# A change to a kernel

A Trainium2 kernel in Tile for eight cores. Each change is traced through the code before it is run; then its result is given, and at the end why.

## The inputs

From the reference program:

~~~python
kernel_name = 'mk_prb_d1_jaxref_r8_2b400a'
_drawn_inputs = setup_float32
def setup_float32(seed: int=0):
    np.random.seed(seed)
    _w = jnp.asarray
    def _L0_attn_setup():
        import jax, jax.numpy as jnp
        import numpy as np
        B, S, D, H, F = (4, 1024, 128, 16, 64)
        DK = D // H
        EPS = 1e-06
        def _heads(x, W, b):
            y = jnp.einsum('bsd,de->bse', x, W) + b
            return y.reshape(x.shape[0], x.shape[1], H, DK).transpose(0, 2, 1, 3)
        key = jax.random.key(0)
        ks = jax.random.split(key, 6)
        scale = 1.0 / np.sqrt(D)
        x = jax.random.normal(ks[0], (B, S, D), dtype=jnp.float32)
        Wq = jax.random.normal(ks[1], (D, D), dtype=jnp.float32) * scale
        Wk = jax.random.normal(ks[2], (D, D), dtype=jnp.float32) * scale
        Wv = jax.random.normal(ks[3], (D, D), dtype=jnp.float32) * scale
        Wo = jax.random.normal(ks[4], (D, D), dtype=jnp.float32) * scale
        rw = jax.random.normal(ks[5], (H, DK, F), dtype=jnp.float32) / np.sqrt(DK)
        zb = jnp.zeros((D,), dtype=jnp.float32)
        return {'x': x, 'Wq': Wq, 'bq': zb, 'Wk': Wk, 'bk': zb, 'Wv': Wv, 'bv': zb, 'Wo': Wo, 'bo': zb, 'rw': rw}
    _L0_attn_in = _L0_attn_setup()
    def _L0_ffn_setup():
        import jax, jax.numpy as jnp
        import numpy as np
        E, H, I = (8, 128, 512)
        B, S = (4, 256)
        key = jax.random.key(0)
        k0, k1, k2, k3 = jax.random.split(key, 4)
        s = 0.02
        return {'hidden_states': jax.random.normal(k0, (B, S, H), dtype=jnp.float32), 'w1': jax.random.normal(k1, (E, H, I), dtype=jnp.float32) * s, 'b1': jnp.zeros((E, I), dtype=jnp.float32), 'w2': jax.random.normal(k2, (E, I, H), dtype=jnp.float32) * s, 'b2': jnp.zeros((E, H), dtype=jnp.float32), 'wr': jax.random.normal(k3, (H, E), dtype=jnp.float32) * s, 'br': jnp.zeros((E,), dtype=jnp.float32)}
    _L0_ffn_in = _L0_ffn_setup()
    _d = {'L0_attn_x': _L0_attn_in['x'], 'L0_attn_Wq': _L0_attn_in['Wq'], 'L0_attn_bq': _L0_attn_in['bq'], 'L0_attn_Wk': _L0_attn_in['Wk'], 'L0_attn_bk': _L0_attn_in['bk'], 'L0_attn_Wv': _L0_attn_in['Wv'], 'L0_attn_bv': _L0_attn_in['bv'], 'L0_attn_Wo': _L0_attn_in['Wo'], 'L0_attn_bo': _L0_attn_in['bo'], 'L0_attn_rw': _L0_attn_in['rw'], 'L0_ffn_w1': _L0_ffn_in['w1'], 'L0_ffn_b1': _L0_ffn_in['b1'], 'L0_ffn_w2': _L0_ffn_in['w2'], 'L0_ffn_b2': _L0_ffn_in['b2'], 'L0_ffn_wr': _L0_ffn_in['wr'], 'L0_ffn_br': _L0_ffn_in['br']}
    _x0 = _d['L0_attn_x']
    _d['L0_attn_x'] = jax.random.normal(jax.random.fold_in(jax.random.key(0), 1), (16, 256, 128), dtype=_x0.dtype)
    del _x0
    return _d
def setup_float32(seed=0):
    import zlib
    import numpy as np
    out = dict(_drawn_inputs(seed))
    spreads = {'L0_attn_bq': (0.0, 0.8),
     'L0_attn_bk': (0.0, 0.8),
     'L0_attn_bv': (0.0, 0.1),
     'L0_attn_bo': (0.0, 0.1),
     'L0_ffn_b1': (0.0, 0.636),
     'L0_ffn_b2': (0.0, 0.1),
     'L0_ffn_br': (0.0, 0.1)}
    factors = {}
    for name, (base, spread) in spreads.items():
        noise = np.random.default_rng([zlib.crc32(name.encode()), seed]).standard_normal(out[name].shape)
        drawn = base * np.exp(spread * noise) if base else spread * noise
        out[name] = jnp.asarray(drawn.astype(out[name].dtype))
    for name, factor in factors.items():
        out[name] = (out[name] * factor).astype(out[name].dtype)
    return out
def setup_inputs():
    return {k: jnp.asarray(v).astype(jnp.bfloat16) for k, v in setup_float32(0).items()}
~~~

## The kernel

This version passes the check below.

~~~python
import concourse.bass as bass
import concourse.tile as tile
from concourse import mybir
from concourse.libnrt import ArmIdentity, get_dma_mask_from_physical
F32 = mybir.dt.float32
F16 = mybir.dt.float16
BF = mybir.dt.bfloat16
I32 = mybir.dt.int32
U16 = mybir.dt.uint16
ACTF = mybir.ActivationFunctionType
OP = mybir.AluOpType
AX = mybir.AxisListType
PE, ACT, DVE = mybir.EngineType.PE, mybir.EngineType.Activation, mybir.EngineType.DVE
POOL, SP = mybir.EngineType.Pool, mybir.EngineType.SP
EPS = 1e-6
def input_shard_spec():
    return {"L0_attn_x": (("core_a", "core_b", "hbm"), None, None)}
def kernel(tc, ins, outs):
    nc = tc.nc
    x = ins["L0_attn_x"]
    out = outs[0]
    phys_of = {ArmIdentity(k, n=128).logical: ArmIdentity(k, n=128).pa for k in range(128)}
    with (
        tc.tile_pool(name="w", bufs=1) as wp,
        tc.tile_pool(name="ps", bufs=8, space=bass.MemoryType.PSUM) as pp,
    ):
        def sb(shape, dt, name):
            return wp.tile(shape, dt, name=name)
        def mm(shape=(128, 512), dt=F32, name="mm"):
            return pp.tile(list(shape), dt, name=name, tag="mm")
        order = tc.manual_schedule(engines={PE, ACT, DVE, POOL, SP})
        order.__enter__()
        xs = sb([128, 4, 128], BF, "xs")
        wr = sb([128, 8], BF, "wr")
        rwl = sb([128, 64], BF, "rwl")
        brb = sb([128, 8], BF, "brb")
        bqk = sb([128, 2], BF, "bqk")
        bvb = sb([128, 128], BF, "bvb")
        b1p = sb([128, 512], BF, "b1p")
        b2z = sb([128, 4, 128], BF, "b2z")
        MT = sb([128, 128], BF, "MT")
        ones = sb([128, 128], BF, "ones")
        epst = sb([128, 1], F32, "epst")
        dum = sb([128, 2], F32, "dum")
        nc.vector.memset(epst[:], 1e-5)
        nc.scalar.activation(out=dum[:, 0:1], in_=epst[:], func=ACTF.Sqrt)
        nc.vector.memset(ones[:], 1.0)
        nc.vector.memset(b1p[:], 0.0)
        nc.vector.memset(b2z[:], 0.0)
        MG = sb([128, 128], BF, "MG")
        nc.gpsimd.memset(MG[:], 0.0)
        nc.gpsimd.memset(MG[:, 32:33], 1.0)
        w1 = sb([128, 8, 512], BF, "w1")
        w2 = sb([128, 8, 512], BF, "w2")
        W = {k: sb([128, 128], BF, k) for k in ("Wk", "Wq", "Wv", "Wo")}
        def ldw(k):
            nc.sync.dma_start(out=W[k][:], in_=ins["L0_attn_" + k][:, :])
        nc.sync.dma_start(out=xs[:].rearrange("p (b j) d -> p b (j d)", b=2), in_=x.rearrange("b (p j) d -> p b (j d)", p=128))
        def bcast(k, n):
            return ins[k].rearrange("(o d) -> o d", o=1).to_broadcast([128, n])
        def up_w(a, b):
            nc.sync.dma_start(out=w1[:, a:b, :], in_=ins["L0_ffn_w1"][a:b].rearrange("e k i -> k e i"))
        with nc.allow_non_contiguous_dma(reason="bias columns"):
            nc.sync.dma_start(out=wr[:], in_=ins["L0_ffn_wr"][:, :])
            nc.sync.dma_start(out=brb[:], in_=bcast("L0_ffn_br", 8))
            ldw("Wk")
            up_w(0, 2)
            nc.sync.dma_start(out=rwl[:], in_=ins["L0_attn_rw"].rearrange("h k f -> (h k) f"))
            nc.sync.dma_start(out=bqk[:, 1:2], in_=ins["L0_attn_bk"].rearrange("(p o) -> p o", o=1))
            ldw("Wq")
            nc.sync.dma_start(out=bqk[:, 0:1], in_=ins["L0_attn_bq"].rearrange("(p o) -> p o", o=1))
        up_w(2, 4)
        ldw("Wv")
        nc.sync.dma_start(out=b1p[0:8, :], in_=ins["L0_ffn_b1"][:, :])
        up_w(4, 6)
        nc.sync.dma_start(out=b1p[32:40, :], in_=ins["L0_ffn_b1"][:, :])
        nc.sync.dma_start(out=bvb[:], in_=bcast("L0_attn_bv", 128))
        up_w(6, 8)
        ldw("Wo")
        for g in range(2):
            nc.sync.dma_start(out=w2[:, g * 4:g * 4 + 4, :].rearrange("p e (c d) -> p e c d", c=4), in_=ins["L0_ffn_w2"][g * 4:g * 4 + 4].rearrange("e (p c) d -> p e c d", p=128))
        for c in range(4):
            nc.sync.dma_start(out=b2z[8 * c:8 * c + 8, c, :], in_=ins["L0_ffn_b2"][:, :])
        nc.sync.dma_start(out=b2z[32:33, :, :], in_=ins["L0_attn_bo"].rearrange("(o c d) -> o c d", o=1, c=1).to_broadcast([1, 4, 128]))
        w1v = w1[:].rearrange("k e (p c) -> k e c p", c=4)
        w2v = w2[:].rearrange("p e (c d) -> p e c d", c=4)
        b1v = b1p[:].rearrange("k (p c) -> k c p", c=4)
        ltp = sb([128, 4, 128], BF, "ltp")
        nc.vector.memset(ltp[:], 0.0)
        mean = sb([128, 128], BF, "mean")
        nc.vector.memset(mean[:], 1.0 / 128)
        epsm = sb([128, 128], BF, "epsm")
        nc.vector.memset(epsm[:], EPS)
        vaug = sb([128, 4, 16, 9], BF, "vaug")
        nc.vector.memset(vaug[:].rearrange("p c h d -> p (c h) d")[:, :, 8:9], 1.0)
        ident = sb([128, 128], BF, "ident")
        nc.gpsimd.memset(ident[:], 1.0)
        nc.gpsimd.affine_select(out=ident[:], in_=ident[:], pattern=[[-1, 128]], compare_op=OP.is_equal, fill=0.0, base=0, channel_multiplier=1)
        ec = sb([128, 2, 8], F32, "ec")
        nc.gpsimd.iota(ec[:], pattern=[[1, 2], [1, 8]], base=0, channel_multiplier=0, allow_small_or_imprecise_dtypes=True)
        tri = sb([128, 128], BF, "tri")
        nc.gpsimd.memset(tri[:], 1.0)
        nc.gpsimd.affine_select(out=tri[:], in_=tri[:], pattern=[[1, 128]], compare_op=OP.is_gt, fill=0.0, base=0, channel_multiplier=-1)
        hm = sb([128, 16], BF, "hm")
        nc.gpsimd.memset(hm[:], 1.0)
        nc.gpsimd.affine_select(out=hm[:], in_=hm[:], pattern=[[-8, 16]], compare_op=OP.is_ge, fill=0.0, base=0, channel_multiplier=1)
        nc.gpsimd.affine_select(out=hm[:], in_=hm[:], pattern=[[8, 16]], compare_op=OP.is_ge, fill=0.0, base=7, channel_multiplier=-1)
        m2 = sb([128, 2], F32, "m2")
        nc.gpsimd.memset(m2[:], 1.0)
        nc.gpsimd.affine_select(out=m2[:, 0:1], in_=m2[:, 0:1], pattern=[[0, 1]], compare_op=OP.is_gt, fill=0.0, base=64, channel_multiplier=-1)
        nc.gpsimd.affine_select(out=m2[:, 1:2], in_=m2[:, 1:2], pattern=[[0, 1]], compare_op=OP.is_ge, fill=0.0, base=-64, channel_multiplier=1)
        sgn = sb([128, 1], F32, "sgn")
        nc.gpsimd.memset(sgn[:], 1.0)
        nc.gpsimd.affine_select(out=sgn[:], in_=sgn[:], pattern=[[0, 1]], compare_op=OP.is_ge, fill=-1.0, base=31, channel_multiplier=-1)
        cst = sb([128, 2, 8], BF, "cst")
        nc.gpsimd.memset(cst[:], 4.0)
        nc.gpsimd.memset(cst[:, 0, 0:7], 0.0)
        neg = sb([128, 128], BF, "neg")
        nc.gpsimd.memset(neg[:], -1.0)
        sd = sb([1, 2, 3], F32, "sd")
        nc.gpsimd.memset(sd[:, 0, :], 1.0)
        nc.gpsimd.memset(sd[:, 1, :], -1.0)
        vals = sb([1, 22], I32, "vals")
        vf = sb([1, 22], F32, "vf")
        nc.gpsimd.memset(vf[:, 20:21], 1.0)
        nc.gpsimd.memset(vf[:, 21:22], -1.0)
        iot = sb([128, 512], F16, "iot")
        nc.gpsimd.iota(iot[:], pattern=[[1, 512]], base=0, channel_multiplier=0, allow_small_or_imprecise_dtypes=True)
        h4 = sb([128, 4], BF, "h4")
        nc.gpsimd.tensor_tensor(out=h4[:], in0=hm[:, 0:4], in1=hm[:, 4:8], op=OP.add)
        junk = mm()
        def warm(n):
            for _ in range(n):
                nc.tensor.matmul(junk[:, 0:128], lhsT=ones[:], rhs=ones[:], start=True, stop=True)
        warm(18)
        xTp = [mm((128, 256), BF) for _ in range(2)]
        xT = sb([128, 512], BF, "xT")
        for b in range(2):
            for c in range(2):
                nc.tensor.transpose(xTp[b][:, c * 128:(c + 1) * 128], xs[:, 2 * b + c, :], ident[:])
            nc.scalar.activation(out=xT[:, b * 256:(b + 1) * 256], in_=xTp[b][:], func=ACTF.Copy)
        lp = mm((128, 8))
        nc.tensor.matmul(lp[:], lhsT=ones[:], rhs=wr[:], start=True, stop=True)
        lq = mm((128, 4, 8))
        warm(7)
        st = sb([128, 4, 6], F32, "st")
        mv = sb([128, 4, 2], F32, "mv")
        for c in range(4):
            nc.vector.bn_stats(out=st[:, c, :], in_=xs[:, c, :])
        for c in range(4):
            nc.vector.bn_aggr(out=mv[:, c, :], in_=st[:, c, :])
        mw = sb([128, 4, 8], F32, "mw")
        nc.vector.tensor_tensor(out=mw[:], in0=mv[:, :, 0:1].to_broadcast([128, 4, 8]), in1=lp[:].unsqueeze(1).to_broadcast([128, 4, 8]), op=OP.mult)
        sg = sb([128, 4], F32, "sg")
        L = sb([128, 4, 8], F32, "L")
        rstd = sb([128, 4], F32, "rstd")
        nmr = sb([128, 4], F32, "nmr")
        nc.scalar.activation(out=sg[:], in_=mv[:, :, 1], func=ACTF.Sqrt, bias=epst[:, 0:1])
        nc.scalar.activation(out=dum[:, 1:2], in_=epst[:], func=ACTF.Gelu)
        for c in range(4):
            nc.tensor.matmul(lq[:, c, :], lhsT=xT[:, c * 128:(c + 1) * 128], rhs=wr[:], start=True, stop=True)
        nc.vector.tensor_tensor(out=mw[:], in0=lq[:], in1=mw[:], op=OP.subtract)
        nc.vector.tensor_tensor(out=L[:], in0=brb[:].unsqueeze(1).to_broadcast([128, 4, 8]), in1=sg[:].unsqueeze(2).to_broadcast([128, 4, 8]), op=OP.mult)
        nc.vector.reciprocal(out=rstd[:], in_=sg[:])
        xnTp = mm(dt=BF)
        m8 = sb([128, 4, 8], F32, "m8")
        ix = sb([128, 4, 8], U16, "ix")
        M = sb([128, 4, 8], BF, "M")
        nc.vector.tensor_tensor(out=L[:], in0=L[:], in1=mw[:], op=OP.add)
        nc.vector.scalar_tensor_tensor(out=nmr[:], in0=mv[:, :, 0], scalar=-1.0, in1=rstd[:], op0=OP.mult, op1=OP.mult)
        xn = sb([128, 4, 128], BF, "xn")
        for c in (2, 3):
            nc.gpsimd.tensor_scalar(out=xn[:, c, :], in0=xs[:, c, :], scalar1=rstd[:, c:c + 1], scalar2=nmr[:, c:c + 1], op0=OP.mult, op1=OP.add)
        nc.scalar.activation(out=xn[:, 1, :], in_=xs[:, 1, :], func=ACTF.Identity, bias=nmr[:, 1:2], scale=rstd[:, 1:2])
        warm(8)
        warm(3)
        nc.gpsimd.tensor_tensor(out=h4[:], in0=h4[:], in1=hm[:, 8:12], op=OP.add)
        nc.gpsimd.tensor_tensor(out=h4[:], in0=h4[:], in1=hm[:, 12:16], op=OP.add)
        BD = sb([128, 4, 64], BF, "BD")
        nc.gpsimd.tensor_tensor(out=BD[:], in0=rwl[:].unsqueeze(1).to_broadcast([128, 4, 64]), in1=h4[:].unsqueeze(2).to_broadcast([128, 4, 64]), op=OP.mult)
        bd = BD[:].rearrange("p h f -> p (h f)")
        for c in range(4):
            nc.vector.max(out=m8[:, c, :], in_=L[:, c, :])
        for c in range(4):
            nc.vector.max_index(out=ix[:, c, :], in_max=m8[:, c, :], in_values=L[:, c, :])
        nc.vector.tensor_scalar(out=xn[:, 0, :], in0=xs[:, 0, :], scalar1=rstd[:, 0:1], scalar2=nmr[:, 0:1], op0=OP.mult, op1=OP.add)
        nc.vector.tensor_tensor(out=ltp[:].rearrange("p c (a e) -> p c a e", a=4)[:, :, 0:2, 0:8], in0=ix[:, :, 0:1].unsqueeze(3).to_broadcast([128, 4, 2, 8]), in1=ec[:].unsqueeze(1).to_broadcast([128, 4, 2, 8]), op=OP.is_lt)
        nc.vector.tensor_tensor(out=M[:], in0=ix[:, :, 0:1].to_broadcast([128, 4, 8]), in1=ec[:, 0, :].unsqueeze(1).to_broadcast([128, 4, 8]), op=OP.is_equal)
        xnT = sb([128, 512], BF, "xnT")
        g = sb([128, 4], F32, "g")
        nc.vector.tensor_tensor(out=g[:], in0=m8[:, :, 0], in1=m8[:, :, 1], op=OP.subtract)
        nc.vector.tensor_tensor(out=g[:], in0=g[:], in1=rstd[:], op=OP.mult)
        qT = sb([128, 512], BF, "qT")
        kT = sb([128, 512], BF, "kT")
        kp = sb([128, 4, 1024], BF, "kp")
        qp = sb([128, 8, 512], BF, "qp")
        kvb = sb([128, 2, 8, 2, 9], BF, "kvb")
        att = sb([128, 4, 16, 8], BF, "att")
        va = vaug[:].rearrange("p c h d -> p c (h d)")
        def proj(t, wn, i):
            p = mm()
            nc.tensor.matmul(p[:], lhsT=W[wn][:], rhs=xnT[:], start=True, stop=True)
            nc.scalar.activation(out=t[:], in_=p[:], func=ACTF.Identity, bias=bqk[:, i:i + 1])
        def vproj():
            p = mm()
            for c in range(4):
                nc.tensor.matmul(p[:, c * 128:(c + 1) * 128], lhsT=xnT[:, c * 128:(c + 1) * 128], rhs=W["Wv"][:], start=True, stop=True)
            return lambda: nc.vector.tensor_tensor(out=vaug[:, :, :, 0:8], in0=p[:].rearrange("p (c h d) -> p c h d", c=4, d=8), in1=bvb[:].rearrange("p (h d) -> p h d", d=8).unsqueeze(1).to_broadcast([128, 4, 16, 8]), op=OP.add)
        def relu(o, i, act, eps):
            if act:
                nc.scalar.activation(out=o, in_=i, func=ACTF.Relu)
            else:
                nc.vector.tensor_scalar(out=o, in0=i, scalar1=0.0, scalar2=EPS if eps else None, op0=OP.max, op1=OP.add if eps else OP.bypass)
        def kfeat(b, on):
            ps = [mm((128, 2, 256)) for _ in range(4)]
            for c in range(2):
                for r in range(4):
                    t = (2 * b + c) * 128
                    nc.tensor.matmul(ps[r][:, c, :], lhsT=kT[32 * r:32 * r + 32, t:t + 128], rhs=bd[32 * r:32 * r + 32, :], start=True, stop=True, skip_group_check=True)
            assert on in ("dada", "adad")
            kplain.append(on.index("a"))
            return [lambda r=r: relu(kp[:, 2 * b:2 * b + 2, r * 256:(r + 1) * 256], ps[r][:], on[r] == "a", True) for r in range(4)]
        kplain = []
        def qfeat(k, on):
            ps = [mm() for _ in range(4)]
            for r in range(4):
                nc.tensor.matmul(ps[r][:], lhsT=bd[32 * r:32 * r + 32, k * 128:(k + 1) * 128], rhs=qT[32 * r:32 * r + 32, :], start=True, stop=True)
            assert on == "dada"
            return [lambda r=r: relu(qp[:, 2 * r + k, :], ps[r][:], on[r] == "a", True) for r in range(4)]
        def run(fs):
            for f in fs:
                f()
        def kvmat(b):
            kvp = mm((128, 144))
            r = kplain[b]
            for c in (2 * b, 2 * b + 1):
                nc.tensor.matmul(kvp[:].rearrange("p (r d) -> p r d", d=36)[:, r::2, :], lhsT=epsm[:], rhs=va[:, c, :].rearrange("p (r d) -> p r d", d=36)[:, r::2, :], start=(c == 2 * b), stop=False, skip_group_check=True)
            for c in (2 * b, 2 * b + 1):
                for j in range(8):
                    nc.tensor.matmul(kvp[:, j * 18:(j + 1) * 18], lhsT=kp[:, c, j * 128:(j + 1) * 128], rhs=va[:, c, j * 18:(j + 1) * 18], start=False, stop=(j == 7 and c == 2 * b + 1), skip_group_check=True)
            nc.vector.tensor_tensor(out=kvb[:, b], in0=kvp[:].rearrange("p (j t d) -> p j t d", t=2, d=9), in1=m2[:].unsqueeze(1).unsqueeze(3).to_broadcast([128, 8, 2, 9]), op=OP.mult)
        def qkv(b):
            kb = kvb[:, b].rearrange("p j t d -> p (j t d)")
            op_ = mm((128, 2, 144))
            kp4, op4 = kb.rearrange("p (r k d) -> p r k d", k=2, d=18), op_[:].rearrange("p c (r k d) -> p c r k d", k=2, d=18)
            for cc in range(2):
                if cc == 0:
                    nc.tensor.matmul(op4[:, :, 1::2].rearrange("p c r k d -> p c r (k d)"), lhsT=epsm[:], rhs=kp4[:, 1::2].rearrange("p r k d -> p r (k d)").unsqueeze(1).to_broadcast([128, 2, 2, 36]), start=True, stop=False, skip_group_check=True)
                c = 2 * b + cc
                for j in range(8):
                    nc.tensor.matmul(op_[:, cc, j * 18:(j + 1) * 18], lhsT=qp[:, j, c * 128:(c + 1) * 128], rhs=kb[:, j * 18:(j + 1) * 18], start=False, stop=True, skip_group_check=True)
            o4 = op_[:].rearrange("p c (h d) -> p c h d", d=9)
            nc.tensor.matmul(o4[:, :, :, 8], lhsT=epsm[:], rhs=mean[:, 0:32].rearrange("p (c h) -> p c h", c=2), start=False, stop=True, skip_group_check=True)
            rn = sb([128, 2, 16], F32, f"rn{b}")
            return [
                lambda: nc.vector.reciprocal(out=rn[:], in_=o4[:, :, :, 8]),
                lambda: nc.vector.tensor_tensor(out=att[:, 2 * b:2 * b + 2], in0=o4[:, :, :, 0:8], in1=rn[:].unsqueeze(3).to_broadcast([128, 2, 16, 8]), op=OP.mult),
            ]
        def xtr(*cs):
            for c in cs:
                nc.tensor.transpose(xnTp[:, c * 128:(c + 1) * 128], xn[:, c, :], ident[:])
        xtr(2, 0, 3)
        q = mm((128, 64))
        qv = q[:, 0:32].rearrange("p (c e) -> p c e", e=8)
        for c in range(4):
            nc.tensor.matmul(qv, lhsT=ones[:, 0:128], rhs=ltp[:, c, 0:8].unsqueeze(1).to_broadcast([128, 4, 8]), start=(c == 0), stop=False, skip_group_check=True)
        for c in range(3):
            nc.tensor.matmul(qv[:, c + 1:4, :], lhsT=ones[:, 0:128], rhs=M[:, c, :].unsqueeze(1).to_broadcast([128, 3 - c, 8]), start=False, stop=False, skip_group_check=True)
        nc.tensor.matmul(qv, lhsT=tri[:], rhs=M[:], start=False, stop=True, skip_group_check=True)
        xtr(1)
        nc.scalar.activation(out=xnT[:], in_=xnTp[:], func=ACTF.Copy)
        nc.scalar.activation(out=g[:], in_=g[:], func=ACTF.Tanh, scale=0.5)
        tqt = mm((128, 28))
        tq = tqt[:, 0:16].rearrange("p (a b) -> p a b", a=2)
        nc.tensor.matmul(tq, lhsT=ones[:], rhs=cst[:], start=True, stop=False, skip_group_check=True)
        for c in range(4):
            nc.tensor.matmul(tq[:, 0, 0:7], lhsT=ones[:], rhs=ltp[:, c, 1:8], start=False, stop=False, skip_group_check=True)
            nc.tensor.matmul(tq[:, 1, 0:7], lhsT=neg[:], rhs=ltp[:, c, 7:0:-1], start=False, stop=(c == 3), skip_group_check=True)
            nc.tensor.matmul(tqt[:, 16:17], lhsT=ltp[:, c, :], rhs=ones[:, 0:1], start=False, stop=(c == 3), skip_group_check=True)
        mq = sb([128, 4, 8], F32, "mq")
        nc.vector.tensor_tensor(out=mq[:], in0=qv, in1=M[:], op=OP.mult)
        pos = sb([128, 4], F32, "pos")
        nc.vector.tensor_reduce(out=pos[:], in_=mq[:], axis=AX.X, op=OP.add)
        P = sb([128, 4, 512], BF, "P")
        T = sb([1, 2, 8], F32, "T")
        ends = sb([1, 2], I32, "ends")
        z = sb([1, 2, 8], F32, "z")
        zt = sb([1, 2, 8], F32, "zt")
        thr = sb([128, 1], F32, "thr")
        inn, outr = T[:, :, 0:3], T[:, :, 1:4]
        some = sb([1, 2, 3], F32, "some")
        om = sb([1, 2, 3], F32, "om")
        two = sb([1, 2, 3], F32, "two")
        df = sb([1, 2, 3], F32, "df")
        ti = sb([1, 2, 3], F32, "ti")
        vv = lambda k: vf[:, 6 * k:6 * k + 6].rearrange("o (a b) -> o a b", a=2)
        def slots(c):
            nc.vector.tensor_scalar(out=P[:, c, :], in0=iot[:], scalar1=pos[:, c:c + 1], scalar2=None, op0=OP.is_equal)
        nc.vector.tensor_copy(out=T[:], in_=tq[0:1])
        nc.vector.tensor_copy(out=thr[:], in_=tqt[:, 16:17])
        slots(0)
        nc.vector.tensor_tensor(out=some[:], in0=outr, in1=inn, op=OP.is_gt)
        nc.vector.scalar_tensor_tensor(out=df[:], in0=inn, scalar=2.0, in1=outr, op0=OP.mult, op1=OP.subtract)
        slots(1)
        nc.vector.scalar_tensor_tensor(out=two[:], in0=df[:], scalar=0.0, in1=some[:], op0=OP.is_ge, op1=OP.mult)
        nc.gpsimd.tensor_scalar(out=z[:], in0=T[:], scalar1=0.0, scalar2=None, op0=OP.is_equal)
        nc.gpsimd.tensor_tensor(out=vv(2), in0=inn, in1=sd[:], op=OP.mult)
        nc.gpsimd.tensor_scalar(out=om[:], in0=outr, scalar1=1.0, scalar2=None, op0=OP.max)
        nc.scalar.activation(out=zt[:], in_=z[:], func=ACTF.Copy, scale=1000.0)
        nc.gpsimd.tensor_tensor(out=zt[:], in0=zt[:], in1=T[:], op=OP.add)
        nc.gpsimd.tensor_tensor(out=ti[:], in0=two[:], in1=inn, op=OP.mult)
        nc.gpsimd.tensor_scalar(out=vv(1), in0=two[:], scalar1=1.0, scalar2=None, op0=OP.add)
        nc.gpsimd.tensor_tensor(out=vv(0), in0=om[:], in1=ti[:], op=OP.subtract)
        slots(2)
        nc.vector.tensor_reduce(out=vf[:, 18:20], in_=zt[:], axis=AX.X, op=OP.min)
        slots(3)
        with nc.allow_low_precision(reason="a count of at most 7"):
            nc.vector.tensor_reduce(out=ends[:], in_=z[:], axis=AX.X, op=OP.add)
        nc.gpsimd.tensor_copy(out=vals[:], in_=vf[:])
        oh = sb([128, 512], BF, "oh")
        nc.vector.tensor_scalar(out=oh[:], in0=iot[:], scalar1=thr[:, 0:1], scalar2=sgn[:, 0:1], op0=OP.is_ge, op1=OP.mult)
        xsp = [mm((128, 256)) for _ in range(2)]
        xsT = sb([128, 512], BF, "xsT")
        def scatter(c):
            for s in range(2):
                nc.tensor.matmul(xsp[s][:], lhsT=xn[:, c, :], rhs=P[:, c, s * 256:(s + 1) * 256], start=(c == 0), stop=(c == 3))
        warm(4)
        proj(kT, "Wk", 1)
        scatter(0)
        proj(qT, "Wq", 0)
        scatter(1)
        vadd = vproj()
        scatter(2)
        scatter(3)
        kf = kfeat(0, "adad")
        PG = sb([128, 4, 512], BF, "PG")
        PT = sb([128, 16, 128], BF, "PT")
        def gated(eng, c):
            if eng is nc.scalar:
                eng.activation(out=PG[:, c, :], in_=P[:, c, :], func=ACTF.Copy, scale=g[:, c:c + 1])
            else:
                eng.tensor_scalar(out=PG[:, c, :], in0=P[:, c, :], scalar1=g[:, c:c + 1], scalar2=None, op0=OP.mult)
            nc.sync.dma_start_transpose(out=PT[:, 4 * c:4 * c + 4, :], in_=PG[:, c, :])
        nc.vector.tensor_copy(out=xsT[:, 0:256], in_=xsp[0][:])
        nc.vector.tensor_scalar(out=g[:], in0=g[:], scalar1=0.5, scalar2=0.5, op0=OP.mult, op1=OP.add)
        gated(nc.vector, 3)
        nc.scalar.activation(out=xsT[:, 256:512], in_=xsp[1][:], func=ACTF.Copy)
        run(kf)
        vadd()
        gated(nc.scalar, 2)
        why = "clamped to the window by the max and min above"
        _, fe = nc.values_load_multi_w_load_instructions(ends[0:1, 0:2], engines=[POOL], min_val=0, max_val=7, skip_runtime_bounds_check_because=why)
        wf1 = sb([128, 2, 512], BF, "wf1")
        wf2 = sb([128, 2, 512], BF, "wf2")
        for s in range(2):
            nc.gpsimd.tensor_copy(out=wf1[:, s, :], in_=w1[:, bass.ds(fe[s] if s == 0 else 7 - fe[s], 1), :].squeeze(1))
        wf1v = wf1[:].rearrange("k e (p c) -> k e c p", c=4)
        wf2v = wf2[:].rearrange("p e (c d) -> p e c d", c=4)
        for c in range(2):
            gated(nc.gpsimd, c)
        for s in range(2):
            nc.gpsimd.tensor_copy(out=wf2[:, s, :], in_=w2[:, bass.ds(fe[s] if s == 0 else 7 - fe[s], 1), :].squeeze(1))
        gath = sb([128, 8, 512], BF, "gath")
        nc.gpsimd.tensor_copy(out=gath[:, 0, 0:2], in_=PT[:, 11:16:4, 0])
        nc.gpsimd.memset(gath[:, 0, 0:2], 0.0)
        regs = [nc.tensor.shape_register(i) for i in range(8)]
        passes = [(3, 2, 0), (2, 1, 0), (1, 0, 0), (4, 5, 1), (5, 4, 1), (6, 3, 1), ("f", 6, 0), ("f", 7, 1)]
        def windows():
            _, nv = nc.values_load_multi_w_load_instructions(vals[0:1, :], engines=[PE], min_val=-512, max_val=512, skip_runtime_bounds_check_because=why)
            one, mone = nv[20], nv[21]
            d = lambda i: [(mone if i // 3 else one, nv[i]), (nv[12 + i], nv[6 + i]), (one, one), (one, one)]
            f = lambda i: [(mone if i else one, nv[18 + i]), (one, one), (one, one), (one, one)]
            nc.tensor.move_shape(regs[0:4], [d(i) for i in range(4)])
            nc.tensor.move_shape(regs[4:8], [d(4), d(5), f(0), f(1)])
        windows()
        def win(a, i, side):
            return (a[:, ::-1] if side else a).shape_from_register(regs[i])
        h = sb([128, 4, 512], BF, "h")
        def up(c):
            p = mm()
            for (e, i, side) in passes:
                lw = wf1v[:, side, c, :] if e == "f" else w1v[:, e, c, :]
                nc.tensor.matmul(win(p[:], i, side), lhsT=lw, rhs=win(xsT[:], i, side), start=True, stop=False, skip_group_check=True)
                nc.tensor.matmul(win(p[:], i, side), lhsT=b1v[:, c, :], rhs=win(oh[:], i, side), start=False, stop=True, skip_group_check=True)
            return lambda: nc.scalar.activation(out=h[:, c, :], in_=p[:], func=ACTF.Gelu)
        gl = up(0)
        kf = kfeat(1, "dada")
        gl()
        run(kf)
        nc.vector.tensor_tensor(out=MG[:, 0:32].rearrange("p (c e) -> p c e", c=4), in0=M[:], in1=g[:].unsqueeze(2).to_broadcast([128, 4, 8]), op=OP.mult)
        gl = up(1)
        gl()
        kvmat(0)
        run(qfeat(0, "dada"))
        mt = mm((128, 128), BF)
        nc.tensor.transpose(mt[:], MG[:], ident[:])
        nc.vector.tensor_copy(out=MT[:], in_=mt[:])
        gl = up(2)
        gl()
        run(qfeat(1, "dada"))
        gl = up(3)
        gl()
        kvmat(1)
        n0 = qkv(0)
        run(n0)
        yp = mm()
        attT = sb([128, 512], BF, "attT")
        for (e, i, side) in passes:
            for c in range(4):
                lw = wf2v[:, side, c, :] if e == "f" else w2v[:, e, c, :]
                nc.tensor.matmul(win(yp[:], i, side), lhsT=lw, rhs=win(h[:, c, :], i, side), start=(c == 0), stop=(c == 3), skip_group_check=True)
        yT = sb([128, 512], BF, "yT")
        for s in range(2):
            nc.scalar.activation(out=yT[:, s * 256:(s + 1) * 256], in_=yp[:, s * 256:(s + 1) * 256], func=ACTF.Copy)
        acc = [None] * 4
        def atr(b):
            p = mm((128, 256), BF)
            for k in range(2):
                nc.tensor.transpose(p[:, k * 128:(k + 1) * 128], att[:, 2 * b + k].rearrange("p h d -> p (h d)"), ident[:])
            return lambda: nc.vector.tensor_copy(out=attT[:, b * 256:(b + 1) * 256], in_=p[:])
        def ytr(k):
            nc.tensor.matmul(ysp[k][:], lhsT=yT[:, k * 128:(k + 1) * 128], rhs=ident[:], start=True, stop=True)
        def bias2(c, first):
            nc.tensor.matmul(acc[c][:], lhsT=MT[:], rhs=b2z[:, c, :], start=first, stop=False)
        def addx(c):
            nc.tensor.matmul(acc[c][:], lhsT=ident[:], rhs=xs[:, c, :], start=False, stop=False)
        def wo(c, first, last):
            nc.tensor.matmul(acc[c][:], lhsT=attT[:, c * 128:(c + 1) * 128], rhs=W["Wo"][:], start=first, stop=last)
        def unperm(k, c, last):
            nc.tensor.matmul(acc[c][:], lhsT=PT[:, c * 4 + k, :], rhs=ys[:, k, :], start=False, stop=last and k == 3)
        def finish(b):
            nc.vector.tensor_tensor(out=fin[b][:, 0, :], in0=acc[2 * b][:], in1=xs[:, 2 * b, :], op=OP.add)
            nc.scalar.activation(out=fin[b][:, 1, :], in_=acc[2 * b + 1][:], func=ACTF.Copy)
        ys = sb([128, 4, 128], BF, "ys")
        fin = [sb([128, 2, 128], BF, f"fin{b}") for b in range(2)]
        cp0 = atr(0)
        cp0()
        n1 = qkv(1)
        ysp = [mm((128, 128)) for _ in range(4)]
        for c in (0, 1):
            acc[c] = mm((128, 128))
        ytr(0)
        ytr(1)
        wo(0, True, False)
        wo(1, True, False)
        ytr(2)
        ytr(3)
        for k in (0, 2):
            nc.scalar.activation(out=ys[:, k, :], in_=ysp[k][:], func=ACTF.Copy)
        n1[0]()
        for k in (1, 3):
            nc.vector.tensor_copy(out=ys[:, k, :], in_=ysp[k][:])
        n1[1]()
        bias2(0, False)
        bias2(1, False)
        addx(1)
        for k in range(4):
            unperm(k, 0, True)
            unperm(k, 1, True)
        f2 = [f[:].rearrange("p c d -> p (c d)") for f in fin]
        ov = out.rearrange("(r b) (p j) d -> p r b (j d)", b=2, p=128)
        finish(0)
        nc.scalar.dma_start(out=ov[:, 0, 0], in_=f2[0])
        for c in (3, 2):
            acc[c] = mm((128, 128))
            bias2(c, True)
        addx(3)
        cp1 = atr(1)
        cp1()
        for k in range(4):
            unperm(k, 3, False)
        for k in range(4):
            unperm(k, 2, False)
        wo(2, False, True)
        wo(3, False, True)
        finish(1)
        nc.scalar.dma_start(out=ov[:, 0, 1], in_=f2[1])
        order.__exit__(None, None, None)
        with tc.collective(replica_groups=[list(range(8))], shared_outs=[gath[:]], sems=4) as cc:
            for arm in tc.SwitchCoreId([POOL, SP], n=128):
                r = arm.logical % 8
                dst = phys_of[arm.logical - r]
                def lanes(k):
                    return get_dma_mask_from_physical(phys_of[arm.logical - r + k].phys, dst.phys)
                if r:
                    for b in range(2):
                        cc.remote_dma(gath[:, r, b * 256:(b + 1) * 256], f2[b], remote_sem=cc.sems[r // 4 * 2 + b], pid=dst.pnc, routing_id=dst.rid, dma_engine_mask=lanes(r))
                else:
                    cc.wait_entry_barrier(synchronizes=[gath[:]])
                    for b in range(2):
                        for half in range(2):
                            k0, k1 = max(1, 4 * half), 4 * half + 4
                            got = gath[:, k0:k1, b * 256:(b + 1) * 256]
                            cc.wait_inc(cc.sems[2 * half + b], sum(bin(lanes(k)).count("1") for k in range(k0, k1)), acquire=[got])
                            nc.sync.dma_start(out=ov[:, k0:k1, b], in_=got)
~~~

## The check

Each version is built for the chip and then run in the instruction-level simulator with its race detector on. The run must end, and the outputs must be finite and agree with the reference within bounds. A version can fail by a data race, a semaphore race, a deadlock, NaN or inf, wrong values, a read of memory that it has not written, or a refusal by the build. The simulator fills memory that was never written with NaN and refuses most reads of bytes that still belong to an earlier tile. Tile gives a tile its slot at its first write; tiles of one tag take their slots in the order in which the code first writes them, while other ready work may be reordered; a deadlock over slots is found when the kernel is built. The race detector takes semaphore waits and drains, with what follows from them, as order. Queue order serves between TensorE's matmuls and transposes, except in the row-tile case below; on another engine it does not order a compute instruction's write after an earlier compute instruction's read, whatever the distance. It also counts as data races, when nothing orders them, two engines on one PSUM bank and 32-partition quadrant, reads included; two matmuls from different row tiles of one tiling mode into one bank and quadrant; and two Pool instructions in which different Q7 cores both read or both write the same 16 partitions, the cores being counted from each operand's start partition. A wait on an engine's compute instruction covers its earlier compute instructions. Most reads of SBUF or PSUM bytes last written under another tensor's name are refused, padding included.

## Change 1, to the kernel above

~~~diff
--- before.py
+++ after.py
@@ -204,8 +204,11 @@
         def vproj():
             p = mm()
             for c in range(4):
-                nc.tensor.matmul(p[:, c * 128:(c + 1) * 128], lhsT=xnT[:, c * 128:(c + 1) * 128], rhs=W["Wv"][:], start=True, stop=True)
-            return lambda: nc.vector.tensor_tensor(out=vaug[:, :, :, 0:8], in0=p[:].rearrange("p (c h d) -> p c h d", c=4, d=8), in1=bvb[:].rearrange("p (h d) -> p h d", d=8).unsqueeze(1).to_broadcast([128, 4, 16, 8]), op=OP.add)
+                nc.tensor.matmul(p[:, c * 128:(c + 1) * 128], lhsT=xnT[:, c * 128:(c + 1) * 128], rhs=W["Wv"][:], start=(c == 0), stop=False, skip_group_check=True)
+            def fill():
+                nc.tensor.matmul(p[:].rearrange("p (c f) -> p c f", c=4), lhsT=mean[:], rhs=bvb[:].unsqueeze(1).to_broadcast([128, 4, 128]), start=False, stop=True, skip_group_check=True)
+                return lambda: nc.scalar.activation(out=vaug[:, :, :, 0:8], in_=p[:].rearrange("p (c h d) -> p c h d", c=4, d=8), func=ACTF.Copy)
+            return fill
         def relu(o, i, act, eps):
             if act:
                 nc.scalar.activation(out=o, in_=i, func=ACTF.Relu)
@@ -333,6 +336,7 @@
         scatter(2)
         scatter(3)
         kf = kfeat(0, "adad")
+        vcopy = vadd()
         PG = sb([128, 4, 512], BF, "PG")
         PT = sb([128, 16, 128], BF, "PT")
         def gated(eng, c):
@@ -346,8 +350,7 @@
         gated(nc.vector, 3)
         nc.scalar.activation(out=xsT[:, 256:512], in_=xsp[1][:], func=ACTF.Copy)
         run(kf)
-        vadd()
-        gated(nc.scalar, 2)
+        vcopy()
         why = "clamped to the window by the max and min above"
         _, fe = nc.values_load_multi_w_load_instructions(ends[0:1, 0:2], engines=[POOL], min_val=0, max_val=7, skip_runtime_bounds_check_because=why)
         wf1 = sb([128, 2, 512], BF, "wf1")
@@ -387,6 +390,7 @@
         kf = kfeat(1, "dada")
         gl()
         run(kf)
+        gated(nc.vector, 2)
         nc.vector.tensor_tensor(out=MG[:, 0:32].rearrange("p (c e) -> p c e", c=4), in0=M[:], in1=g[:].unsqueeze(2).to_broadcast([128, 4, 8]), op=OP.mult)
         gl = up(1)
         gl()
@@ -460,7 +464,7 @@
         f2 = [f[:].rearrange("p c d -> p (c d)") for f in fin]
         ov = out.rearrange("(r b) (p j) d -> p r b (j d)", b=2, p=128)
         finish(0)
-        nc.scalar.dma_start(out=ov[:, 0, 0], in_=f2[0])
+        nc.sync.dma_start(out=ov[:, 0, 0], in_=f2[0])
         for c in (3, 2):
             acc[c] = mm((128, 128))
             bias2(c, True)
@@ -474,7 +478,7 @@
         wo(2, False, True)
         wo(3, False, True)
         finish(1)
-        nc.scalar.dma_start(out=ov[:, 0, 1], in_=f2[1])
+        nc.sync.dma_start(out=ov[:, 0, 1], in_=f2[1])
         order.__exit__(None, None, None)
         with tc.collective(replica_groups=[list(range(8))], shared_outs=[gath[:]], sems=4) as cc:
             for arm in tc.SwitchCoreId([POOL, SP], n=128):
~~~

### Trace

1. The hunks, in order.
- `vproj`: the four matmuls into `p` now carry `start=(c == 0), stop=False`. A `fill` closure adds one matmul of `mean` against `bvb`, and an ACT Copy into `vaug[:, :, :, 0:8]` replaces the DVE add. Touches one "mm" bank, `bvb`, `mean`, `vaug`.
- After `kf = kfeat(0, "adad")`: `vcopy = vadd()` issues the fill matmul on PE.
- After `run(kf)`: `vadd()` becomes `vcopy()`, and `gated(nc.scalar, 2)` is removed. Touches `PG[:, 2]` and `PT[:, 8:12]`.
- After the second `run(kf)`: `gated(nc.vector, 2)` is added.
- The two output DMAs move from the scalar queue to the sync queue.

2. Accumulation in `vproj`. Trip c=0 has `start=True` and writes columns 0:128. The Trainium skill, on PSUM, says `first_mm` clears the written-bits of the whole 2 KiB bank over the written quadrants; M is 128, so all four quadrants are cleared. Trip c=1 writes 128:256 with bits clear, so it overwrites and sets them; c=3 does the same for 384:512. The fill covers 512 columns, all with bits set, so it adds. No other group opens in that bank, because `p` is a tile of its own. The sums are complete.

3. Value of the fill. `mean` is memset to 1/128, exact in BF16. `bvb` holds the same row on all 128 partitions through `bcast("L0_attn_bv", 128)`. The product is sum over 128 partitions of bvb[f]/128 = bvb[f] for every output row and each of the four c. Output view [128, 4, 128] and rhs view [128, 4, 128] agree at 512 columns. This equals the removed DVE add.

4. Operands and writers. Matmul operands are BF16 SBUF and the output is F32 PSUM. ACT reads PSUM as [128, 4, 16, 8] and writes SBUF BF16 of the same shape, which is legal. `mean` is written by a DVE memset and `bvb` by a sync DMA, both earlier in the code and under those names. The ones column of `vaug` is element 8, untouched by 0:8.

5. Slots of "mm". By first write: junk, two xTp, lp, lq, xnTp, q, tqt fill eight. Then come the kT projection, two xsp, the qT projection, vproj, and four tiles of `kfeat(0)`. The last of those four takes the ninth free slot, which is the kT projection's bank, released by an ACT Identity that stands ahead. Can the fill block? It follows the kfeat matmuls on PE and needs no new slot, only `mean`, memset early on DVE, and `bvb`, whose DMA waits for nothing on PE. The vproj bank is freed by `vcopy()`, placed on ACT before the Gelu of `up(0)`. `up(0)` and `kfeat(1)` need five slots, freed by the qT projection's ACT Identity and by copies and relus that all stand earlier. No cycle follows.

6. The moved `gated` call. Each call does two things: it writes `PG[:, c, :]`, then `nc.sync.dma_start_transpose(out=PT[:, 4 * c:4 * c + 4, :], in_=PG[:, c, :])`. With c=3 it fills `PT[:, 12:16]`, with c=2 `PT[:, 8:12]`, with c=0 `PT[:, 0:4]`, with c=1 `PT[:, 4:8]`.
The code order is now: c=3 on DVE, then c=0 and c=1 on Pool, and c=2 only after `up(0)` and `kfeat(1)`.
Which reads of `PT` lie between? `unperm` comes much later. One more line lies in between: `nc.gpsimd.tensor_copy(out=gath[:, 0, 0:2], in_=PT[:, 11:16:4, 0])`.

7. Indices of that read. `11:16:4` gives 11 and 15. Block 15 belongs to c=3, already issued. Block 11 belongs to 8:12, c=2. Before the change, `gated(nc.scalar, 2)` stood above this copy, so the copy had a writer to wait for. Now the c=2 transpose is traced after it.

8. Could something still put the write first? Tile's dependencies follow the code's order: the read at block 11 has no earlier writer, so no wait is produced for it, and the later transpose becomes a write after this read and waits for the copy. Pool is in `manual_schedule(engines={PE, ACT, DVE, POOL, SP})`, so the copy keeps its place. The transpose of c=2 therefore comes after the copy on every schedule.

9. Does anyone else write those bytes? `PT` is a tile of a `bufs=1` pool with its own name, and no memset touches it. Writes before the copy cover blocks 12:16, 0:4 and 4:8 only. `PT[:, 11, 0]` is never written when read. It is 128 partitions of one BF16 element, holding the NaN fill.

10. Does the following `nc.gpsimd.memset(gath[:, 0, 0:2], 0.0)` excuse it? It overwrites the copied result, so no output takes the NaN and the numbers would still be right. The read itself happens, though, and the check names a read of memory that the version has not written as a failure. Values do not rescue it.

11. Remaining places. `gated(nc.vector, 2)` reads `g` after the 0.5/0.5 rescale and `P[:, 2]` after `slots(2)`, and its transpose stays on the sync queue with the others, so there is still one transposing stream. `unperm` reads `PT[:, c * 4 + k]` later and waits for it. The output DMAs on sync read `f2` after `finish`; their issuing engine changes, and no byte does.

12. Weighing. The V bias rewrite, the slot order and the DMA queues hold up. The Pool copy of `PT[:, 11:16:4, 0]` now precedes the only writer of block 11, on every schedule, early in the run. The forecast is a refused read of unwritten memory; a report of it as NaN on the way is the lesser possibility.

Verdict before the run: it reads memory that it has not written, or goes out of bounds (chance of passing: 4 in 100).

### Result

The version read memory that it had not written, or went out of bounds.

~~~text
concourse.bass_interp.WorkerFailure: Worker process crashed during simulation: 1 (exit code 1), 2 (exit code 1), 3 (exit code 1), 4 (exit code 1), 5 (exit code 1), 6 (exit code 1), 7 (exit code 1), 8 (exit code 1)
Worker 1 raised RuntimeError: Attempt to read data for sbuf tensor PT_412 (id: 79) accessed memory that's partially uninitialized
(The other workers' errors are in this exception's `raised`, and on stderr.)
~~~

## Trying a fix

Steps 7 to 9 found this fault: `PT_412` is `PT`, whose block 11 is unwritten at the Pool copy of `PT[:, 11:16:4, 0]`. Moving that copy and its memset below `gated(nc.vector, 2)` keeps both the wait on the transposes and the new DVE placement.

~~~diff
--- before.py
+++ after.py
@@ -365,6 +365,4 @@
             nc.gpsimd.tensor_copy(out=wf2[:, s, :], in_=w2[:, bass.ds(fe[s] if s == 0 else 7 - fe[s], 1), :].squeeze(1))
         gath = sb([128, 8, 512], BF, "gath")
-        nc.gpsimd.tensor_copy(out=gath[:, 0, 0:2], in_=PT[:, 11:16:4, 0])
-        nc.gpsimd.memset(gath[:, 0, 0:2], 0.0)
         regs = [nc.tensor.shape_register(i) for i in range(8)]
         passes = [(3, 2, 0), (2, 1, 0), (1, 0, 0), (4, 5, 1), (5, 4, 1), (6, 3, 1), ("f", 6, 0), ("f", 7, 1)]
@@ -392,4 +390,6 @@
         run(kf)
         gated(nc.vector, 2)
+        nc.gpsimd.tensor_copy(out=gath[:, 0, 0:2], in_=PT[:, 11:16:4, 0])
+        nc.gpsimd.memset(gath[:, 0, 0:2], 0.0)
         nc.vector.tensor_tensor(out=MG[:, 0:32].rearrange("p (c e) -> p c e", c=4), in0=M[:], in1=g[:].unsqueeze(2).to_broadcast([128, 4, 8]), op=OP.mult)
         gl = up(1)
~~~

Blocks 11 and 15 now both have an earlier transpose to wait for. Pool then waits behind `up(0)` and `kfeat(1)`, but its `wf1` and `wf2` copies and both `gated` calls already stand ahead, so no cycle forms. No tile or byte of space is added. The remaining risk is a fault that the early crash hid, in the V bias fill or the output DMAs on sync; both traced clean. Chance of passing: 91 in 100.

The patched version passed the check.

The run confirms the cause and the repair in the simulator; the patched version was not run on a chip. The patch cures the fault: the copy again follows the transposes that write both of its blocks, and no line of the change is undone. It gives up the early place of the copy and memset on Pool, which now wait for the later c=2 transpose. The bias fill and the sync output DMAs passed together with it; no run tested either alone.

## Why change 1 failed

The rule is the check's refusal of reads of unwritten memory, which holds even where the result is thrown away. Tile takes its dependencies from the order of the code, so a read waits only for writers above it. Before the change, `gated(nc.scalar, 2)` above the copy protected it.

On a chip the stale value would be harmless, by the code: `nc.gpsimd.memset(gath[:, 0, 0:2], 0.0)` overwrites the same elements, so the reported read is the checker's objection alone. The misplaced copy also no longer made Pool wait for the c=2 transpose; the Trainium skill warns about transposes beside remote writes, and whether that lost wait could matter here is not run.

The trace in hindsight. Steps 6 to 9 decided it, and they hold. Step 12's lesser possibility, a report as NaN, did not occur; the read was refused. Steps 2 to 5 and 11 closed the V bias fill, the slots and the sync output DMAs; the patched version differs from the failing one only in where the `gath` copy and memset stand, so its pass supports those closures in the simulator. Step 10 rightly saw that the `memset` discards the value but did not consider that the copy also orders Pool after the transposes.

To carry over. When a tile's writer is moved later in the code, list every read of each of its blocks, stepped slices such as `11:16:4` and reads whose result is overwritten included, and check that each still follows its writer.
